# A change to a kernel

A Trainium2 kernel in raw Bass. Each change is traced through the code before it is run; then its result is given, and at the end why.

## The inputs

The reference program's inputs, by name, type and shape:

~~~text
L0_attn_x: float32 [4, 1024, 128]
L0_attn_conv_w: float32 [3, 128]
L0_attn_W_bc: float32 [128, 32]
L0_attn_b_bc: float32 [32]
L0_attn_W_dt: float32 [128, 8]
L0_attn_b_dt: float32 [8]
L0_attn_W_dtp: float32 [8, 128]
L0_attn_b_dtp: float32 [128]
L0_attn_A_log: float32 [128, 16]
L0_attn_Dcoeff: float32 [128]
L0_ffn_w_gate: float32 [352, 128]
L0_ffn_w_up: float32 [352, 128]
L0_ffn_w_down: float32 [128, 352]
~~~

## The kernel

This version passes the check below. Parts that the changes do not touch are left out, as marked.

~~~python
import concourse.bass as bass
from concourse import mybir
from contextlib import ExitStack
fp32 = mybir.dt.float32
bf16 = mybir.dt.bfloat16
u16 = mybir.dt.uint16
ALU = mybir.AluOpType
ACT = mybir.ActivationFunctionType
AX = mybir.AxisListType
BATCH, LENGTH, D = 4, 1024, 128
N = 16
RANK = 8
INNER = 352
UNIT = 512
UNITS = BATCH * LENGTH // UNIT
TILES = UNIT // 128
STATES = 4
E = 128 // STATES
QUADS = D // E
SETS = N // STATES
GROUPS = SETS * QUADS
# ... lines 22 to 24 left out
PAIRS = GROUPS // 2
SET_PAIRS = QUADS // 2
DECAYS = 3
def bank_of(unit, k):
    return 1 if unit == UNITS - 1 and k == GROUPS - 1 else (GROUPS * (unit - UNITS + 1) + k) % DECAYS
BANK_OF = [bank_of(i // GROUPS, i % GROUPS) for i in range(UNITS * GROUPS)]
BANK_FREE = [max([j + 1 for j in range(i) if BANK_OF[j] == BANK_OF[i]], default=0) for i in range(UNITS * GROUPS)]
DB = 2
# ... lines 33 to 43 left out
AT = {
    "pe x": 11, "pe conv": (13,), "pe z": 15, "pe B": (13, 1, 5, 10), "pe C": (5, 6, 8, 10),
    "pe sum": (8, 11, GROUPS, GROUPS), "pe r": 2, "pe xq": 12, "pe gate": (13, 13, 14, 14),
    "pe up": (15, 15, GROUPS, GROUPS), "pe hq": 4, "pe down": (7, 8), "act x": 12, "act window": 15,
    "act C": (4, 7, 9, 10), "act r": 0, "act r variance": 3, "act x1": 3, "act xq": 12, "act hq": 3,
    "act variance": 10, "act y": 11, "act x square": 7, "act h square": 7, "dve db": (15, 3, 7, 11), "dve dtx": 1,
    "dve tiles": (GROUPS, GROUPS, GROUPS + 1, GROUPS + 1),
    "dve x quant": {0: (4, False), 1: (5, True), 2: (5, False), 5: (9, False)},
    "dve h quant": {0: (1, False), 1: (4, False), 2: (5, True), 5: (8, False)}, "pool x norm": 3, "pool xq": 8,
    "pool h norm": 4, "pool h sum": 13, "pool h codes": 15, "pool hq": GROUPS,
# ... lines 54 to 60 stand in the diff
    return NEAR if f.first == UNITS - 2 else AT
def prep_places(u):
# ... lines 63 to 68 stand in the diff
def spread_out(t):
    return t.rearrange("p (b a) -> p b a", a=1).broadcast_to([t.shape[0], t.shape[1], BLOCK])
class Unit:
    def __init__(self, first):
        self.first = first
    def at(self, each, more=0):
        return self.first * each + more
    def nth(self, each, more=0):
        return self.first // 2 * each + more
    def beyond(self, n):
        return self.first >= n
def run(step, tail):
    for i in range(UNITS):
        step(*(Unit(i + n) if 0 <= i + n < UNITS else None for n in (2, 1, 0, -1, -2, -3)), i % 2)
    tail(*(Unit(UNITS - n) for n in (1, 2, 3)), (UNITS - 1) % 2)
def later(s, a, k, ahead, p):
    k += ahead
    unit, k, p = (s, k, p) if k < GROUPS else (a, k - GROUPS, 1 - p)
    return (unit, k, p) if unit is not None else None
class Order:
    def __init__(self, engine, semaphore, per_unit):
        self.engine, self.semaphore, self.per_unit = engine, semaphore, per_unit
    def unit(self, u):
        self.u, self.n = u, 0
    def mark(self, instruction):
        self.n += 1
# ... lines 95 to 100 stand in the diff
    x_tiles = x.rearrange("b (h q p) d -> (b h) p q d", p=128, q=TILES)
    out_tiles = out.rearrange("b (h q p) d -> (b h) p q d", p=128, q=TILES)
    x_rows = x.rearrange("b l d -> d (b l)")
    ctx = ExitStack()
    with ctx:
        ctx.enter_context(nc.allow_non_contiguous_dma(reason="small weights by column; one row of x per unit"))
        def sb(name, shape, dt=fp32):
            return ctx.enter_context(nc.sbuf_tensor(name, shape, dt))
        def pb(name, shape):
            return ctx.enter_context(nc.psum_tensor(name, shape, fp32))
        def sem(name):
            return ctx.enter_context(nc.semaphore(name))
# ... lines 113 to 115 left out
        wbc_rep = sb("wbc_rep", [128, 2, SETS, 128])
        bbc_rep = sb("bbc_rep", [128, 2, SETS])
# ... lines 118 to 121 left out
        alog = sb("alog", [128, QUADS, N])
        bbc = sb("bbc", [128, 2 * N])
        table_in = sb("table_in", [128, 2])
        aexp = sb("aexp", [128, QUADS, N])
        aneg = sb("aneg", [128, QUADS, SETS])
# ... lines 127 to 140 left out
        u_feat = [sb(f"u_feat{h}", [128, UNIT]) for h in range(2)]
        tanh_c = sb("tanh_c", [128, UNIT])
        half_taps = sb("half_taps", [128, 3])
        dtx = sb("dtx", [128, 2, UNIT])
        dt_rep = [sb(f"dt_rep{h}", [128, QUADS, 2, UNIT]) for h in range(2)]
        c_rep = [sb(f"c_rep{h}", [128, SETS, UNIT]) for h in range(2)]
        db = [sb(f"db{j}", [128, QUADS, UNIT]) for j in range(DB)]
        states = [sb("states0", [128, GROUPS, UNIT]), sb("states1", [128, ODD_STATES, UNIT])]
        product = sb("product", [128, PRODUCTS, 2, UNIT])
        conv_0 = product[:, 0, 0, :]
        wdt_t, wdtp = (states[1][0:RANK, 3, i * D:(i + 1) * D] for i in range(2))
        r_feat = sb("r_feat", [128, UNIT])
        norm_bufs = [(sb(f"var{n}", [128, TILES]), sb(f"var_eps{n}", [128, TILES]), sb(f"rstd{n}", [128, TILES]))
                     for n in range(2)]
        x1 = [sb(f"x1_{h}", [128, TILES, D]) for h in range(X1)]
        xq = sb("xq", [128, TILES, D])
        xq_t = sb("xq_t", [128, UNIT])
# ... lines 158 to 163 stand in the diff
            def __init__(self, blocks, rows):
                self.amax, self.scale, self.inv = blocks
                self.norm, self.magic, self.square = rows
        ROW = 8
        def quant_buffers(name, width):
            blocks = width // BLOCK
            lines = blocks // ROW + (blocks // ROW + 1) % 2
            return Quant([sb(f"{name}_amax", [128, lines, ROW + 1])] +
                         [sb(f"{name}_{what}", [128, lines * ROW]) for what in ("scale", "inv")],
# ... lines 173 to 200 left out
        ps_f2 = pb("ps_f2", [128, 512])
# ... lines 202 to 207 left out
        near_up = (ps_f2, ps_decay[0], ps_decay[1], ps_f2)
        last_r, last_r_twin, last_x_norm, last_scale = ps_decay[0], ps_y, ps_b, ps_y[:, 0:TILES * D // BLOCK]
        last_gate = (ps_f1, ps_b, ps_y, ps_decay[0])
        last_up = (ps_f2, ps_decay[2], ps_f2, ps_decay[2])
        last_turn = (ps_decay[1], ps_decay[2], ps_decay[2], ps_decay[1])
        last_order = (0, 1, 3, 2)
        last_down = (ps_f1, ps_f2, ps_y, ps_decay[0])
        in_bank = (0, TILES - 1)
        last_q = [tail_quant(i, last_gate[i][:, 0:INNER] if i in in_bank else tail_norm[:, i]) for i in range(TILES)]
        last_states = [states[1][:], dt_rep[0][:].rearrange("p c i t -> p (c i) t"), c_rep[0][:]]
        def groups(s, k, n):
            if s.first < UNITS - 1:
                t = states[s.first % 2]
# ... lines 221 to 226 left out
        def gate_bank(f, i):
            return near_gate[i] if f.first == UNITS - 2 else (ps_f1, ps_f2)[i % 2]
        def up_bank(f, i):
            return near_up[i] if f.first == UNITS - 2 else (ps_f1, ps_f2)[i % 2]
        taps_in = sem("taps_in")
        z_in = sem("z_in")
        vec_in = sem("vec_in")
        alog_in = sem("alog_in")
        w_in = sem("w_in")
        masks = sem("masks")
        conv_order = sem("conv_order")
        tap_diag_done = sem("tap_diag_done")
        conv_done = sem("conv_done")
# ... lines 240 to 245 stand in the diff
        z_weights = sem("z_weights")
        z_ready = sem("z_ready")
        scan_ready = sem("scan_ready")
        setup_order = sem("setup_order")
        wq_ready = sem("wq_ready")
        wt_ready = sem("wt_ready")
        wt_taken = sem("wt_taken")
        x_in = [sem(f"x_in{h}") for h in range(2)]
        halo_in = [sem(f"halo_in{h}") for h in range(2)]
# ... lines 255 to 261 left out
        dt_in = [sem(f"dt_in{c}") for c in range(QUADS)]
        b_mm = sem("b_mm")
        decay_done = sem("decay_done")
        db_done = sem("db_done")
        scan_done = sem("scan_done")
# ... lines 267 to 281 left out
        xq_evac = sem("xq_evac")
# ... lines 283 to 323 left out
        def _(sp):
            def load(a, o):
                unit = a.at(1)
                if a.beyond(2):
# ... lines 328 to 330 left out
            def load_halo(a, o):
                row = a.at(UNIT, -1 if o else UNIT)
                if a.beyond(2):
                    sp.wait_ge(sum_done, a.at(SETS, 1 - 2 * SETS))
                halo = x_feat[1][:, 0:1] if o else x_feat[0][:, UNIT + 1:UNIT + 2]
                sp.dma_start(halo, x_rows[:, bass.ds(row, 1)]).then_inc(halo_in[o], 16)
            load(Unit(0), 0)
            sp.dma_start(taps[:], conv_w.rearrange("k d -> d k")).then_inc(taps_in, 16)
            load_halo(Unit(0), 0)
# ... lines 340 to 357 left out
            load(Unit(1), 1)
            load_halo(Unit(1), 1)
            def replicate(a, o, quarters=range(QUADS)):
                sp.wait_ge(dt_out, a.at(1, 1))
                sp.wait_ge(dtx_done, a.at(1, 1))
                for c in quarters:
                    for n in range(STATES):
                        sp.dma_start(dt_rep[o][n * E:(n + 1) * E, c], dtx[c * E:(c + 1) * E]).then_inc(dt_in[c], 16)
# ... lines 366 to 379 left out
            replicate(Unit(0), 0, (0, 2, 3))
# ... lines 381 to 390 left out
            for o in range(2):
                sp.wait_ge(stored[o], 16 * (UNITS // 2 + o))
        @block.scalar
        def _(act):
            channels = a_log.rearrange("(c a e) k -> c a e k", c=QUADS, a=1)
            for c in range(QUADS):
                act.dma_start(alog[:, c, :], channels[c].broadcast_to([STATES, E, N])).then_inc(alog_in, 16)
# ... lines 398 to 403 left out
            def decay(s, k, p):
                m, c = k // QUADS, k % QUADS
                if m == 0:
                    act.wait_ge(dt_in[c], s.at(16 * STATES, 16 * STATES))
                i = s.at(GROUPS, k)
                if BANK_FREE[i]:
                    act.wait_ge(scan_done, BANK_FREE[i])
                nc.scalar.activation(ps_decay[BANK_OF[i]][:], dt_rep[p][:, c, 0, :], ACT.Exp,
                                     scale=aneg[:, c, m:m + 1]).then_inc(decay_done, 1)
            def head(a):
# ... lines 414 to 417 left out
                act.wait_ge(alog_in, 16 * QUADS)
# ... lines 419 to 421 left out
                for n in range(STATES):
                    rows = slice(n * E, (n + 1) * E)
                    nc.scalar.activation(aneg[rows], aexp[rows].rearrange("p c (m n) -> p n c m", n=STATES)[:, n],
# ... lines 425 to 428 left out
                nc.scalar.activation(dtx[:, 0, :], ps_prep[:], ACT.Softplus, bias=bz[:]).then_inc(dt_out, 1)
                act.wait_ge(dtx_done, 1)
                act.wait_ge(dt_out, 1)
                for n in range(STATES):
                    act.dma_start(dt_rep[0][n * E:(n + 1) * E, 1], dtx[E:2 * E]).then_inc(dt_in[1], 16)
# ... lines 434 to 436 left out
                act.wait_ge(scan_ready, 1 + STATES)
# ... lines 438 to 441 left out
            def c_of_first(m):
                act.wait_ge(head_c, m + 1)
                nc.scalar.activation(c_rep[0][:, m, :], ps_y[:], ACT.Identity,
                                     bias=bbc_rep[:, 1, m:m + 1]).then_inc(head_c_done, 1)
            def setup_weights(slot):
                if slot == 7:
                    act.wait_ge(wt_ready, 1)
                    nc.scalar.activation(gate_t[:], ps_f1[:, 0:INNER], ACT.Copy, scale=CODE_SCALE).then_inc(wt_taken, 1)
                    act.wait_ge(wt_ready, 2)
                    nc.scalar.activation(up_t[:], ps_f2[:, 0:INNER], ACT.Copy, scale=CODE_SCALE).then_inc(wt_taken, 1)
                if slot == 10:
                    act.wait_ge(wt_ready, 3)
                    for j, (_, rows) in enumerate(CHUNKS):
                        nc.scalar.activation(down_t[0:rows, j, :], ps_f1[0:rows, j * D:(j + 1) * D], ACT.Copy,
                                             scale=CODE_SCALE / HIDDEN_SCALE).then_inc(wt_taken, 1)
            def x_of(a, o):
                act.wait_ge(prep_mm, a.at(PREP_MM, 1))
                if a.beyond(2):
                    act.wait_ge(sum_done, a.at(SETS, 1 - 2 * SETS))
                nc.scalar.activation(x_feat[o][:, 1:UNIT + 1], ps_prep[:], ACT.Copy).then_inc(prep_evac, 1)
# ... lines 462 to 469 stand in the diff
                    act.wait_ge(dt_in[c], a.at(16 * STATES))
                act.wait_ge(prep_mm, a.at(PREP_MM, 3))
                nc.scalar.activation(dtx[:, 0, :], ps_prep[:], ACT.Softplus, bias=bz[:]).then_inc(dt_out, 1)
                nc.scalar.activation(ps_prep[:], ps_prep[:], ACT.Softplus, bias=bz[:]).then_inc(dt_done, 1)
            def c_of(a, o, m):
                act.wait_ge(prep_mm, a.at(PREP_MM, 4 + m))
                if m == 0 and a.beyond(2):
                    act.wait_ge(product_done, a.at(PAIRS, -PAIRS))
                nc.scalar.activation(c_rep[o][:, m, :], ps_prep[:], ACT.Identity,
                                     bias=bbc_rep[:, 1, m:m + 1]).then_inc(prep_evac, 1)
            def silu_of(f, i):
                act.wait_ge(gate_mm, f.at(2 + TILES, 3 + i))
                if i == 0 and f.beyond(1):
# ... lines 483 to 498 left out
            def variance(u, n, tile, out=None):
                if u.beyond(1):
# ... lines 501 to 505 left out
            def rstd_of(u, n):
                var, log_var, rstd = norm_bufs[n]
                act.wait_ge(var_done[n], u.at(1, 1))
                nc.scalar.activation(log_var[:], var[:], ACT.Ln, bias=eps[:, 0:1]).then_inc(ln_done[n], 1)
# ... lines 510 to 513 left out
            def gate(f, slot):
                if slot == AT["act r"]:
                    act.wait_ge(sum_done, f.at(SETS, SETS))
                    nc.scalar.activation(r_feat[:], ps_y[:], ACT.Copy).then_inc(res_done, 1)
                if slot == AT["act xq"]:
                    act.wait_ge(gate_mm, f.at(2 + TILES, 2))
                    nc.scalar.activation(xq_t[:], ps_f1[:], ACT.Copy).then_inc(xq_evac, 1)
                if f.first == UNITS - 2 and slot == NEAR["act tables"]:
                    tables(SILU)
                if f.first == UNITS - 2 and 0 <= slot - NEAR["act tiles"] < TILES:
                    silu_of(f, slot - NEAR["act tiles"])
            def x1_of(f):
                act.wait_ge(rstd_done[0], f.at(1, 1))
                if f.beyond(X1):
                    act.wait_ge(down_mm, f.at(4, 4 - 4 * X1))
                for i in range(TILES):
                    last = nc.scalar.activation(x1[f.first % X1][:, i, :], r_tile(i), ACT.Copy,
                                                scale=norm_bufs[0][2][:, i:i + 1])
                last.then_inc(x1_done, 1)
            def square_x(f, norm):
                act.wait_ge(x_norm_done, f.at(1, 1))
                if f.beyond(1):
# ... lines 536 to 541 left out
            def down(h, o, slot, bank, rstd_here=False, out=None):
                for j in range(len(CHUNKS)):
                    if slot == AT["act hq"] + j:
                        rows = CHUNKS[j][1]
                        act.wait_ge(down_mm, h.at(4, 1 + j))
                        nc.scalar.activation(hq_t[0:rows, j, :], bank[0:rows, :], ACT.Copy).then_inc(hq_evac, 1)
# ... lines 548 to 554 left out
            def normalised(h, o, tile, n=1, uses=0):
                act.wait_ge(rstd_done[n], h.at(1, 1 + uses))
                if h.beyond(2):
                    act.wait_ge(stored[o], h.nth(16))
                for i in range(TILES):
                    last = nc.scalar.activation(
                        y_out[o][:, i * D:(i + 1) * D], tile(i), ACT.Copy, scale=norm_bufs[n][2][:, i:i + 1])
                last.then_inc(y_done, 1)
            def step(b, a, s, f, g, h, p):
                first = not s.beyond(1)
                for k in range(GROUPS):
# ... lines 566 to 571 stand in the diff
                        if k == FIRST["act x"]:
                            x_of(a, 1 - p)
                        if k == FIRST["act window"]:
                            window(a, 1 - p, None)
                        setup_weights(k)
                    if f is not None:
                        gate(f, k)
                    if f is not None and k == AT["act r variance"]:
                        act.wait_ge(gate_mm, f.at(2 + TILES, 1))
                        variance(f, 0, r_tile)
# ... lines 582 to 586 left out
                    if h is not None:
                        down(h, 1 - p, k, ps_f2, True)
                    if a is not None:
                        for m, slot in enumerate(prep_places(a)["act C"]):
# ... lines 591 to 598 left out
            def tail(f, g, h, p):
# ... lines 600 to 623 left out
                def finish(n):
                    var, log_var, rstd = (t[:, 2 * n:2 * n + 2] for t in norm_bufs[0])
                    act.wait_ge(last_var, 2 * n + 2)
                    nc.scalar.activation(log_var, var, ACT.Ln, bias=eps[:, 0:1]).then_inc(last_ln, 1)
# ... lines 628 to 638 left out
                act.wait_ge(sum_done, f.at(SETS, SETS))
# ... lines 640 to 648 left out
                for i in range(TILES):
                    last = nc.scalar.activation(x1[f.first % X1][:, i, :], r_of_last(i), ACT.Copy,
# ... lines 651 to 654 left out
                nc.scalar.activation(xq_t[:], last_r[:], ACT.Copy).then_inc(xq_evac, 1)
# ... lines 656 to 680 left out
            head(Unit(0))
            run(step, tail)
        @block.gpsimd
        def _(pool):
# ... lines 685 to 690 left out
            pool.wait_ge(masks, 4)
            order_x, order_h = Order(pool, x_code_order, POOL_CODES), Order(pool, h_code_order, POOL_CODES)
            def times_c(s, j, p):
                pool.wait_ge(scan_done, s.at(GROUPS, 2 * j + 2))
                if j % SET_PAIRS == 0 and not s.beyond(1):
                    pool.wait_ge(head_c_done, j // SET_PAIRS + 1)
                elif j == 0:
                    pool.wait_ge(prep_evac, s.at(PREP_EVAC, PREP_EVAC))
                if j % SET_PAIRS == 0 and (s.beyond(1) or j >= PRODUCTS):
# ... lines 700 to 705 stand in the diff
                nc.gpsimd.tensor_tensor(var_eps[:], var[:], eps[:], ALU.add).then_inc(norm_order, 1)
                pool.wait_ge(norm_order, 1)
                nc.gpsimd.tensor_tensor(rstd[:], var_eps[:], power[:], ALU.pow).then_inc(rstd_done[0], 1)
            def code_sum(order, u, b, width, magic_done):
                order.unit(u)
                pool.wait_ge(magic_done, u.at(1, 1))
                order.mark(nc.gpsimd.tensor_tensor(b.norm[:, 0:width], b.norm[:, 0:width], b.magic[:, 0:width], ALU.add))
            def code_sub(order, b, width):
                order.need()
                order.mark(nc.gpsimd.tensor_tensor(b.magic[:, 0:width], b.norm[:, 0:width], b.magic[:, 0:width],
                                                   ALU.subtract))
            def gate(f, slot):
                if slot == AT["pool x norm"]:
                    pool.wait_ge(x_inv_done, f.at(1, 1))
                    nc.gpsimd.tensor_tensor(blocked(qx.norm[:]), blocked(flat(x1[f.first % X1][:])),
                                            spread_out(qx.inv[:, 0:TILES * D // BLOCK]), ALU.mult).then_inc(x_norm_done, 1)
                if slot == AT["pool xq"]:
# ... lines 723 to 725 left out
                    if f.beyond(1):
                        pool.wait_ge(gate_mm, f.at(2 + TILES, 2 - 2 - TILES))
                    nc.gpsimd.tensor_tensor(blocked(flat(xq[:])), blocked(qx.magic[:, 0:TILES * D]),
                                            spread_out(qx.scale[:, 0:TILES * D // BLOCK]), ALU.mult).then_inc(xq_done, 1)
            def quant(g, slot):
                if slot == AT["pool h norm"]:
                    pool.wait_ge(h_inv_done, g.at(1, 1))
                    nc.gpsimd.tensor_tensor(blocked(qh.norm[:]), blocked(flat(hidden[:])),
                                            spread_out(qh.inv[:]), ALU.mult).then_inc(h_norm_done, 1)
                if slot == AT["pool h sum"]:
                    code_sum(order_h, g, qh, TILES * INNER, h_magic_done)
                if slot == AT["pool h codes"]:
                    code_sub(order_h, qh, TILES * INNER)
                if slot == AT["pool hq"]:
                    order_h.need()
                    if g.beyond(1):
                        pool.wait_ge(down_mm, g.at(4, -1))
                    nc.gpsimd.tensor_tensor(blocked(flat(hq[:])), blocked(qh.magic[:]),
# ... lines 744 to 749 stand in the diff
                        quant(g, k)
                    if a is None and k == GROUPS - 1 and AT["pool hq"] >= GROUPS:
                        quant(g, AT["pool hq"])
                    if h is not None:
                        quant(h, k + GROUPS)
                    if f is not None:
                        gate(f, k)
            def tail(f, g, h, p):
                def normalise(i):
                    pool.wait_ge(last_inv, i)
                    nc.gpsimd.tensor_tensor(blocked(last_q[i].norm), blocked(hidden[:, i, :]),
                                            spread_out(last_q[i].inv), ALU.mult).then_inc(last_norm, 1)
                def code(i):
                    q = last_q[i]
                    order_last.unit(Unit(i - 1))
# ... lines 765 to 769 left out
                    nc.gpsimd.tensor_tensor(blocked(tail_hq[:, i]), blocked(q.magic), spread_out(q.scale),
                                            ALU.mult).then_inc(last_hq, 1)
# ... lines 772 to 782 left out
            def head():
# ... lines 784 to 789 left out
                nc.gpsimd.tensor_tensor(blocked(wquant), blocked(norm), spread_out(qh.scale[:, 0:WCOLS // BLOCK]),
                                        ALU.mult).then_inc(wq_ready, 1)
# ... lines 792 to 794 left out
        def _(dve):
            setup = Order(dve, setup_order, 0)
            codes = Order(dve, code_order, 0)
            codes.unit(Unit(0))
            order_g = Order(dve, gate_order, DVE_GATE)
            order_q = Order(dve, quant_order, DVE_QUANT)
            setup.unit(Unit(0))
# ... lines 802 to 809 left out
            nc.vector.tensor_scalar(half_taps[:], taps[:], 0.5, None, ALU.mult).then_inc(conv_order, 1)
            nc.vector.tensor_scalar(center[:], ident[:], 1.0 / D, None, ALU.subtract)
            nc.vector.tensor_reduce(out=gather[:], in_=ident[:].rearrange("p (n e) -> p e n", n=STATES),
# ... lines 813 to 815 left out
            nc.vector.tensor_scalar(conv_0, x_feat[0][:, 1:UNIT + 1], half_taps[:, 1:2], None,
                                    ALU.mult).then_inc(conv_order, 1)
            dve.wait_ge(conv_order, 2)
            nc.vector.scalar_tensor_tensor(out=conv_0, in0=x_feat[0][:, 0:UNIT], scalar=half_taps[:, 0:1], in1=conv_0,
                                           op0=ALU.mult, op1=ALU.add).then_inc(conv_order, 1)
            dve.wait_ge(conv_order, 3)
            dve.wait_ge(halo_in[0], 16)
            nc.vector.scalar_tensor_tensor(out=conv_0, in0=x_feat[0][:, 2:UNIT + 2], scalar=half_taps[:, 2:3], in1=conv_0,
                                           op0=ALU.mult, op1=ALU.add).then_inc(conv_done, 1)
# ... lines 825 to 829 left out
            nc.vector.scalar_tensor_tensor(out=u_feat[0][:], in0=tanh_c[:], scalar=1.0, in1=conv_0,
                                           op0=ALU.add, op1=ALU.mult).then_inc(u_done, 1)
            dve.wait_ge(vec_in, 16 * 3)
            for n in range(STATES):
                rows = slice(n * E, (n + 1) * E)
                setup.mark(nc.vector.tensor_copy(bbc_rep[rows].rearrange("p k m -> p (k m)"),
                                                 bbc[rows].rearrange("p (q n) -> p n q", n=STATES)[:, n]))
            for i in range(2):
                nc.vector.tensor_copy(
                    wbc_rep[:, i].rearrange("p m (n e) -> p (m n) e", n=STATES),
# ... lines 840 to 842 left out
            nc.vector.tensor_scalar(skip_diag[:], ident[:], dskip1[:], None, ALU.mult).then_inc(selectors, 1)
# ... lines 844 to 847 left out
            def quant_op(n, src, dst, b, width, twice=1.0):
# ... lines 849 to 860 left out
                if n == 1 and wide:
                    return nc.vector.tensor_scalar(b.scale[:].rearrange("p (a r) -> p a r", r=ROW), b.amax[:, :, 0:ROW],
                                                   1.0 / (6.0 * TIE_DOWN), 1e-12 * twice, ALU.mult, ALU.max)
                if n == 1 and b.square is not None:
                    return nc.vector.tensor_scalar(b.scale.rearrange("p (a r) -> p a r", a=TAIL_ROWS), b.amax,
                                                   1.0 / (6.0 * TIE_DOWN), 1e-12 * twice, ALU.mult, ALU.max)
                if n == 1:
                    return nc.vector.tensor_scalar(b.scale[:, 0:blocks], amax[:, 0:blocks], 1.0 / (6.0 * TIE_DOWN),
                                                   1e-12 * twice, ALU.mult, ALU.max)
                if n == 2:
                    return nc.vector.reciprocal(b.inv[:, 0:blocks], b.scale[:, 0:blocks])
                if n == 3:
                    return nc.vector.tensor_tensor(blocked(norm), blocked(src), spread_out(b.inv[:, 0:blocks]),
                                                   ALU.mult)
# ... lines 875 to 877 left out
                if n == 5:
                    return nc.vector.tensor_scalar(magic, magic, 1.0, MAGIC, ALU.max, ALU.mult)
# ... lines 880 to 887 left out
                return nc.vector.tensor_tensor(blocked(dst), blocked(norm), spread_out(b.scale[:, 0:blocks]),
                                               ALU.mult)
            def head():
                dve.wait_ge(dt_out, 1)
                nc.vector.tensor_tensor(dtx[:, 1, :], dtx[:, 0, :], x_feat[0][:, 1:UNIT + 1], ALU.mult).then_inc(dtx_done, 1)
                for i in range(3):
                    last = nc.vector.tensor_scalar(tap_diag[:, i], ident[:], taps[:, i:i + 1], None, ALU.mult)
# ... lines 895 to 899 left out
                    if n < 5:
                        setup.mark(last)
                    else:
                        last.then_inc(w_magic_done, 1)
            def half_times_b(part):
                cs = slice(2 * part, 2 * part + 2)
                dve.wait_ge(b_mm, 1)
                for c in range(QUADS)[cs]:
                    dve.wait_ge(dt_in[c], 16 * STATES)
                nc.vector.scalar_tensor_tensor(
# ... lines 910 to 916 stand in the diff
                if s.beyond(1) or m >= DB:
                    dve.wait_ge(scan_done, s.at(GROUPS, QUADS * (m - DB + 1)))
                nc.vector.scalar_tensor_tensor(
                    out=db[m % DB][:], in0=over(ps_b[:], QUADS), scalar=bbc_rep[:, 0, m:m + 1], in1=dt_rep[p][:, :, 1, :],
                    op0=ALU.add, op1=ALU.mult).then_inc(db_done, 1)
            def scan(s, k, p):
                ring = states[p].shape[1]
                if s.first == UNITS - 1 and k >= ring:
                    if k == ring + 2 * QUADS:
                        dve.wait_ge(product_done, s.at(PAIRS))
                elif p == 1 and k >= ring:
                    dve.wait_ge(product_done, s.at(PAIRS, (k - ring) // 2 + 1))
                elif s.beyond(2):
                    dve.wait_ge(product_done, s.at(PAIRS, (k - ring - GROUPS) // 2 + 1))
                dve.wait_ge(decay_done, s.at(GROUPS, k + 1))
# ... lines 932 to 938 stand in the diff
                    initial=states[0][:, k, UNIT - 1:UNIT] if p else 0.0,
                    op0=ALU.mult, op1=ALU.add).then_inc(scan_done, 1)
            def dtx_of(a, o):
                dve.wait_ge(dt_done, a.at(1))
                for c in range(QUADS):
                    dve.wait_ge(dt_in[c], a.at(16 * STATES))
                nc.vector.tensor_tensor(dtx[:, 1, :], ps_prep[:], x_feat[o][:, 1:UNIT + 1],
                                        ALU.mult).then_inc(dtx_done, 1)
            def gate(f, slot, early):
                src = flat(x1[f.first % X1][:])
                for n in [n for n, place in AT["dve x quant"].items() if place == (slot, early)]:
                    if n == 0:
                        order_g.unit(f)
                        dve.wait_ge(x1_done, f.at(1, 1))
                        if f.beyond(1):
                            dve.wait_ge(xq_done, f.at(1))
                    elif n == 5:
                        dve.wait_ge(x_square_done, f.at(1, 1))
                        if f.beyond(1):
# ... lines 958 to 963 left out
                    elif n == 5:
# ... lines 965 to 968 left out
                for i in [i for i, place in enumerate(places(f)["dve tiles"]) if place == slot and not early]:
                    dve.wait_ge(silu_done, f.at(TILES, i + 1))
                    dve.wait_ge(up_mm, f.at(TILES, i + 1))
                    nc.vector.tensor_tensor(hidden[:, i, :], hidden[:, i, :], up_bank(f, i)[:, 0:INNER],
                                            ALU.mult).then_inc(hidden_done, 1)
            def quant(g, slot, early):
                for n in [n for n, place in AT["dve h quant"].items() if place == (slot, early)]:
# ... lines 976 to 978 left out
                    elif n == 5:
# ... lines 980 to 982 left out
                    if n == 1 and g.beyond(1):
# ... lines 984 to 987 left out
                    elif n == 5:
# ... lines 989 to 992 left out
            def times_last_c(s, k):
                j = k // 2
                dve.wait_ge(scan_done, s.at(GROUPS, k + 1))
                dve.wait_ge(prep_evac, s.at(PREP_EVAC, PREP_EVAC))
                dve.wait_ge(sum_done, s.at(SETS, (j - PRODUCTS) // SET_PAIRS + 1))
                nc.vector.scalar_tensor_tensor(
                    out=product[:, j % PRODUCTS, k % 2, :], in0=ps_prep[:], scalar=bbc_rep[:, 1, SETS - 1:SETS],
                    in1=groups(s, k, 1)[:, 0, :],
                    op0=ALU.add, op1=ALU.mult).then_inc(last_product, 1)
            def step(b, a, s, f, g, h, p):
                first = not s.beyond(1)
                for k in range(GROUPS):
                    if k == 2 and first:
                        half_times_b(1)
                    if k == 4 and first:
                        times_b(s, 1, p)
# ... lines 1009 to 1015 stand in the diff
                    for early in (True, False):
                        if not early and s is not None:
                            scan(s, k, p)
                        if g is not None:
                            gate(g, k + GROUPS, early)
                            quant(g, k, early)
                        if f is not None:
                            gate(f, k, early)
                    if a is not None and k == prep_places(a)["dve dtx"]:
                        dtx_of(a, 1 - p)
            def tail(f, g, h, p):
# ... lines 1027 to 1042 left out
                def norm_of_x():
# ... lines 1044 to 1052 left out
                    nc.vector.tensor_tensor(blocked(last_x_norm[:]), blocked(last_r_twin[:]), spread_out(x_inv),
                                            ALU.mult).then_inc(x_norm_done, 1)
                    dve.wait_ge(x_norm_done, f.at(1, 1))
                    lines_of_x = D * TILES // BLOCK // ROW
                    codes.mark(nc.vector.tensor_scalar(
                        last_scale.rearrange("p (a r) -> p a r", r=ROW), qx.amax[:, 0:lines_of_x, 0:ROW],
                        1.0 / (6.0 * TIE_DOWN), 1e-12, ALU.mult, ALU.max))
                def codes_of_x():
# ... lines 1061 to 1065 left out
                    codes.mark(nc.vector.tensor_tensor(
# ... lines 1067 to 1069 left out
                        ALU.mult))
# ... lines 1071 to 1077 left out
                    nc.vector.tensor_tensor(blocked(flat(xq[:])), blocked(last_x_norm[:]), spread_out(x_scale),
                                            ALU.mult).then_inc(xq_done, 1)
                def held(i):
                    return last_q[i].norm if i in in_bank else hidden[:, i, :]
                def hidden_of_last(i):
                    dve.wait_ge(last_silu, i + 1)
                    dve.wait_ge(last_up_mm, i + 1)
                    nc.vector.tensor_tensor(held(i), hidden[:, i, :], last_up[i][:, 0:INNER],
                                            ALU.mult).then_inc(last_hidden, 1)
# ... lines 1087 to 1111 left out
                times_last_c(f, GROUPS - 1)
# ... lines 1113 to 1136 left out
        def _(pe):
            pe.wait_ge(masks, 2)
            def head(a):
# ... lines 1140 to 1149 left out
                nc.tensor.matmul(ps_prep[:], wz[:], u_feat[0][:], start=True, stop=True).then_inc(prep_mm, PREP_MM - 1)
                pe.wait_ge(selectors, 1)
                spread_b(a, 0, 0)
                for m in range(3):
                    c_of_first(m)
            def c_of_first(m):
                if m:
                    pe.wait_ge(head_c_done, m)
                nc.tensor.matmul(ps_y[:], wbc_rep[:, 1, m], u_feat[0][:], start=True, stop=True).then_inc(head_c, 1)
            def setup_weights(slot):
# ... lines 1160 to 1165 stand in the diff
                                                       wquant[0:rows, (i * 3 + j) * D:(i * 3 + j + 1) * D],
                                                       ident[0:rows, 0:rows])
                        last.then_inc(wt_ready, 1)
                if slot == 9:
                    pe.wait_ge(wt_taken, 1)
                    for j, (start, rows) in enumerate(CHUNKS):
                        last = nc.tensor.matmul(ps_f1[0:rows, j * D:(j + 1) * D],
                                                wquant[:, 6 * D + start:6 * D + start + rows], center[:],
                                                start=True, stop=True)
                    last.then_inc(wt_ready, 1)
            def sum_states(s, m, p):
                if m == 0 and s.beyond(1):
                    pe.wait_ge(res_done, s.at(1))
                elif m == 0:
                    pe.wait_ge(head_c_done, SETS)
                pe.wait_ge(product_done, s.at(PAIRS, (m + 1) * SET_PAIRS))
                if m == 0:
                    for c in range(QUADS):
                        nc.tensor.matmul(ps_y[c * E:(c + 1) * E, :], skip_diag[:, c * E:(c + 1) * E],
                                         x_feat[p][:, 1:UNIT + 1], start=True, stop=False)
                for c in range(QUADS):
                    last = nc.tensor.matmul(ps_y[c * E:(c + 1) * E, :], gather[:],
                                            product[:, (m * SET_PAIRS + c // 2) % PRODUCTS, c % 2, :],
                                            start=False, stop=(m == SETS - 1))
                last.then_inc(sum_done, 1)
            def prep(a, o, slot):
                at = prep_places(a)
                if slot == at["pe x"]:
                    pe.wait_ge(x_in[o], a.nth(16, 16))
                    pe.wait_ge(prep_evac, a.at(PREP_EVAC))
                    if not a.beyond(2):
# ... lines 1197 to 1210 left out
                        last.then_inc(prep_mm, 1)
                if slot == at["pe z"]:
                    pe.wait_ge(u_done, a.at(1, 1))
                    nc.tensor.matmul(ps_prep[:], wz[:], u_feat[o][:], start=True, stop=True).then_inc(prep_mm, 1)
            def c_of(a, o, m):
                if m == 0:
                    pe.wait_ge(dtx_done, a.at(1, 1))
                else:
                    pe.wait_ge(prep_evac, a.at(PREP_EVAC, 1 + m))
# ... lines 1220 to 1227 stand in the diff
                    if f.beyond(1):
                        pe.wait_ge(hidden_done, f.at(TILES, -1))
                    else:
                        pe.wait_ge(wt_taken, 5)
                    for i in range(TILES):
                        last = nc.tensor.matmul(ps_f1[:, i * D:(i + 1) * D], r_feat[:, i * 128:(i + 1) * 128],
                                                center[:], start=True, stop=True)
                    last.then_inc(gate_mm, 1)
                if f.first == UNITS - 2 and places(f)["pe xq"] - 4 <= slot < places(f)["pe xq"]:
# ... lines 1237 to 1244 left out
                if f.first == UNITS - 2:
# ... lines 1246 to 1253 left out
            def gate_of(f, i):
                if i == 0:
                    pe.wait_ge(xq_evac, f.at(1, 1))
                elif i > 1:
                    pe.wait_ge(silu_done, f.at(TILES, i - 1))
                elif f.beyond(2):
                    pe.wait_ge(y_done, f.at(1, -1))
                elif f.beyond(1):
                    pe.wait_ge(hidden_done, f.at(TILES))
                nc.tensor.matmul((ps_f1, ps_f2)[i % 2][:, 0:INNER], xq_t[:, i * 128:(i + 1) * 128], gate_t[:],
                                 start=True, stop=True).then_inc(gate_mm, 1)
            def up_of(f, i):
                pe.wait_ge(*((silu_done, f.at(TILES, 3 + i)) if i < 2 else (hidden_done, f.at(TILES, i - 1))))
                nc.tensor.matmul((ps_f1, ps_f2)[i % 2][:, 0:INNER], xq_t[:, i * 128:(i + 1) * 128], up_t[:],
                                 start=True, stop=True).then_inc(up_mm, 1)
            def unread(bank, n):
                for _ in range(n):
# ... lines 1271 to 1277 stand in the diff
                pe.wait_ge(*gate_free)
                nc.tensor.matmul(near_gate[i][:, 0:INNER], xq_t[:, i * 128:(i + 1) * 128], gate_t[:],
                                 start=True, stop=True).then_inc(gate_mm, 1)
            def near_up_of(f, i):
                before_last = UNITS * GROUPS - GROUPS
                up_free = ((y_done, f.at(1, -1)), (scan_done, before_last + 13), (scan_done, before_last + 16),
                           (hidden_done, f.at(TILES, 1)))[i]
                pe.wait_ge(*up_free)
                nc.tensor.matmul(near_up[i][:, 0:INNER], xq_t[:, i * 128:(i + 1) * 128], up_t[:],
                                 start=True, stop=True).then_inc(up_mm, 1)
# ... lines 1288 to 1293 left out
            def down(h, slot, bank, bank_free=None, turned=0):
                for j, (start, rows) in enumerate(CHUNKS):
                    if slot == AT["pe hq"] + j:
                        if j == 0:
                            pe.wait_ge(hq_done, h.at(1, 1))
                        elif j > turned:
# ... lines 1300 to 1306 left out
                if slot in AT["pe down"]:
# ... lines 1308 to 1311 left out
                    for i in range(n * each, (n + 1) * each):
                        last = project(bank, slice(i * D, (i + 1) * D), x1[h.first % X1][:, i, :],
                                       lambda j, rows: hq_t[0:rows, j, i * 128:(i + 1) * 128])
                    if i == TILES - 1:
                        last.then_inc(down_mm, 1)
            def step(b, a, s, f, g, h, p):
                first = not s.beyond(1)
                for k in range(GROUPS):
                    if g is not None:
                        gate(g, k + GROUPS)
                    if first and k == 1:
                        c_of_first(3)
                    if first and k == 2:
                        spread_b(s, 1, p)
                    for m, slot in enumerate(AT["pe B"]):
# ... lines 1327 to 1333 stand in the diff
                        if slot == GROUPS + k and f is not None and (m == SETS - 1 or f.first < UNITS - 1):
                            sum_states(f, m, 1 - p)
                    if first:
                        setup_weights(k)
                        prep(a, 1 - p, k)
                    if f is not None:
                        gate(f, k)
                    if h is not None:
                        down(h, k, ps_f2, (hidden_done, g.at(TILES, TILES)) if k == AT["pe hq"] else None)
                    if a is not None:
                        for m, slot in enumerate(prep_places(a)["pe C"]):
# ... lines 1345 to 1348 left out
                    if a is None and k == GROUPS - 1:
                        near_gate_of(f, 2)
                        near_gate_of(f, 3)
                        sum_states(s, SETS - 2, p)
            def tail(f, g, h, p):
                def sum_of_last():
                    m = SETS - 1
                    for c in range(QUADS):
# ... lines 1357 to 1361 left out
                def r_of_last():
                    pe.wait_ge(res_done, f.at(1, 1))
                    pe.wait_ge(hidden_done, g.at(TILES, 2))
                    for bank in (last_r_twin, last_r):
                        if bank is last_r:
                            down(h, AT["pe hq"], ps_prep, (last_product, QUADS))
# ... lines 1368 to 1377 left out
                def gate_of_last(i):
                    gate_free = ((silu_done, f.at(TILES)), (xq_done, f.at(1, 1)), (xq_done, f.at(1, 1)),
                                 (xq_evac, f.at(1, 1)))[i]
                    if i == 0:
                        pe.wait_ge(xq_evac, f.at(1, 1))
                    pe.wait_ge(*gate_free)
# ... lines 1384 to 1401 left out
                def project_tile(i):
# ... lines 1403 to 1405 left out
                    project(last_down[i], slice(0, D), x1[f.first % X1][:, i, :],
# ... lines 1407 to 1443 left out
            head(Unit(0))
# ... lines 1445 to 1462 left out
~~~

## The check

Each version is built for the chip and then run in the instruction-level simulator with its race detector on. The run must end, and the outputs must be finite and agree with the reference within bounds. A version can fail by a data race, a semaphore race, a deadlock, NaN or inf, wrong values, a read of memory that it has not written, or a refusal by the build. The simulator fills memory that was never written with NaN and refuses most reads of bytes that still belong to an earlier tile.

## Change 1, to the kernel above

~~~diff
--- before.py
+++ after.py
@@ -54,7 +54,7 @@
 }
 FIRST = {**AT,
     "pe x": 0, "pe conv": (1, 2), "pe z": 3, "pe C": (7, 9, 10, 11), "act x": 0, "act window": 4,
-    "act C": (7, 8, 9, 11), "dve dtx": 6,
+    "act C": (7, 8, 9, 11), "dve dtx": 8,
 }
 NEAR = {**AT, "pe xq": 12, "pe tiles": 13, "act tables": 14, "act tiles": 14, "dve tiles": (16, 17, 18, 19)}
 def places(f):
@@ -63,6 +63,8 @@
     return FIRST if u.first == 1 else AT
 DVE_GATE, DVE_QUANT = 2, 2
 POOL_CODES = 2
+POOL_SET, POOL_UNITS = 2, 2
+POOL_AT = {"pe": (3, 2), "act": (4, 2), "pool": (3, 3)}
 PREP_MM, PREP_EVAC = 3 + SETS, 1 + SETS
 def blocked(t):
     return t.rearrange("p (b k) -> p b k", k=BLOCK)
@@ -95,6 +97,8 @@
         return instruction.then_inc(self.semaphore, 1)
     def need(self, n=None):
         self.engine.wait_ge(self.semaphore, self.u.at(self.per_unit, self.n if n is None else n))
+def spreads(u, m):
+    return u.at(SETS, m + 1) - min(u.first, POOL_UNITS) - (u.first < POOL_UNITS and m >= POOL_SET)
 def over(t, n):
     return t.rearrange("p (a t) -> p a t", a=1).broadcast_to([t.shape[0], n, t.shape[1]])
 def build(nc, x, conv_w, w_bc, b_bc, w_dt, b_dt, w_dtp, b_dtp, a_log, dcoeff, w_gate, w_up, w_down, out):
@@ -158,6 +162,7 @@
         hidden = sb("hidden", [128, TILES, INNER])
         hq = sb("hq", [128, TILES, INNER])
         hq_t = sb("hq_t", [128, 3, UNIT])
+        pool_b = hq_t[:, 1, :]
         squares = [t.rearrange("p (q d) -> p q d", q=TILES) for t in (r_feat[:], hq_t[:, 0, :])]
         y_out = [sb(f"y_out{h}", [128, TILES * D]) for h in range(2)]
         class Quant:
@@ -240,6 +245,9 @@
         head_c = sem("head_c")
         head_c_done = sem("head_c_done")
         db_half = sem("db_half")
+        pool_b_mm = sem("pool_b_mm")
+        pool_b_done = sem("pool_b_done")
+        pool_db = sem("pool_db")
         w_magic_done = sem("w_magic_done")
         w_code_order = sem("w_code_order")
         selectors = sem("selectors")
@@ -462,8 +470,16 @@
             def u_of(a, o):
                 act.wait_ge(prep_mm, a.at(PREP_MM, 2))
                 if a.beyond(2):
-                    act.wait_ge(b_mm, a.at(SETS, -SETS))
+                    act.wait_ge(b_mm, spreads(Unit(a.first - 2), SETS - 1))
+                if POOL_UNITS >= a.first - 1 >= 1:
+                    act.wait_ge(pool_b_mm, a.first - 1)
                 nc.scalar.activation(u_feat[o][:], ps_prep[:], ACT.Silu).then_inc(u_done, 1)
+            def b_for_pool(s):
+                act.wait_ge(pool_b_mm, s.at(1, 1))
+                if s.beyond(1):
+                    act.wait_ge(pool_db, s.at(1))
+                nc.scalar.activation(pool_b, ps_f2[:], ACT.Identity,
+                                     bias=bbc_rep[:, 0, POOL_SET:POOL_SET + 1]).then_inc(pool_b_done, 1)
             def dt_of(a):
                 act.wait_ge(dtx_done, a.at(1))
                 for c in range(QUADS):
@@ -566,6 +582,8 @@
                     at = later(s, a, k, AHEAD, p)
                     if at:
                         decay(*at)
+                    if s.first < POOL_UNITS and k == POOL_AT["act"][s.first]:
+                        b_for_pool(s)
                     if first:
                         if k == 0:
                             c_of_first(3)
@@ -700,6 +718,13 @@
                     pool.wait_ge(sum_done, s.at(SETS, (j - PRODUCTS) // SET_PAIRS + 1))
                 nc.gpsimd.tensor_tensor(product[:, j % PRODUCTS], groups(s, 2 * j, 2),
                                         over(c_rep[p][:, j // SET_PAIRS, :], 2), ALU.mult).then_inc(product_done, 1)
+            def times_b(s, p):
+                for c in range(QUADS):
+                    pool.wait_ge(dt_in[c], s.at(16 * STATES, 16 * STATES))
+                pool.wait_ge(pool_b_done, s.at(1, 1))
+                pool.wait_ge(scan_done, s.at(GROUPS, QUADS * (POOL_SET - DB + 1)))
+                nc.gpsimd.tensor_tensor(db[POOL_SET % DB][:], over(pool_b, QUADS), dt_rep[p][:, :, 1, :],
+                                        ALU.mult).then_inc(pool_db, 1)
             def norm_of(f):
                 var, var_eps, rstd = norm_bufs[0]
                 pool.wait_ge(var_done[0], f.at(1, 1))
@@ -744,6 +769,8 @@
                                             spread_out(qh.scale[:]), ALU.mult).then_inc(hq_done, 1)
             def step(b, a, s, f, g, h, p):
                 for k in range(GROUPS):
+                    if s.first < POOL_UNITS and k == POOL_AT["pool"][s.first]:
+                        times_b(s, p)
                     if s is not None and k % 2 and (a is not None or k < GROUPS - QUADS):
                         times_c(s, k // 2, p)
                     if g is not None:
@@ -910,7 +937,7 @@
                     out=db[0][:, cs], in0=over(ps_b[:], 2), scalar=bbc_rep[:, 0, 0:1], in1=dt_rep[0][:, cs, 1, :],
                     op0=ALU.add, op1=ALU.mult).then_inc(db_done if part else db_half, 1)
             def times_b(s, m, p):
-                dve.wait_ge(b_mm, s.at(SETS, m + 1))
+                dve.wait_ge(b_mm, spreads(s, m))
                 if m == 0:
                     for c in range(QUADS):
                         dve.wait_ge(dt_in[c], s.at(16 * STATES, 16 * STATES))
@@ -932,7 +959,9 @@
                 if k < 2 and not s.beyond(1):
                     dve.wait_ge(db_half, 1)
                 else:
-                    dve.wait_ge(db_done, s.at(SETS, k // QUADS + 1))
+                    if k // QUADS >= POOL_SET and s.first < POOL_UNITS:
+                        dve.wait_ge(pool_db, s.at(1, 1))
+                    dve.wait_ge(db_done, spreads(s, k // QUADS))
                 nc.vector.tensor_tensor_scan(
                     out=groups(s, k, 1)[:, 0, :], data0=ps_decay[BANK_OF[s.at(GROUPS, k)]][:],
                     data1=db[k // QUADS % DB][:, k % QUADS, :],
@@ -1009,7 +1038,7 @@
                     for m, slot in enumerate(AT["dve db"]):
                         if k == slot and m == 0 and a is not None:
                             times_b(a, 0, 1 - p)
-                        if k == slot and m > (1 if first else 0):
+                        if k == slot and m > (1 if first else 0) and not (s.first < POOL_UNITS and m == POOL_SET):
                             times_b(s, m, p)
                     if a is None and k > GROUPS - QUADS:
                         times_last_c(s, k - 1)
@@ -1160,6 +1189,7 @@
                 if slot == 6:
                     pe.wait_ge(wq_ready, 1)
                     pe.wait_ge(z_ready, 2)
+                    pe.wait_ge(pool_b_done, 1)
                     for i, bank in enumerate((ps_f1, ps_f2)):
                         for j, (start, rows) in enumerate(CHUNKS):
                             last = nc.tensor.transpose(bank[:, start:start + rows],
@@ -1220,8 +1250,13 @@
                 nc.tensor.matmul(ps_prep[:], wbc_rep[:, 1, m], u_feat[o][:], start=True, stop=True).then_inc(prep_mm, 1)
             def spread_b(u, m, o):
                 if u.beyond(1) or m:
-                    pe.wait_ge(db_done, u.at(SETS, m))
+                    pe.wait_ge(db_done, spreads(u, m) - 1)
                 nc.tensor.matmul(ps_b[:], wbc_rep[:, 0, m], u_feat[o][:], start=True, stop=True).then_inc(b_mm, 1)
+            def b_for_pool(s, o):
+                if s.beyond(1):
+                    pe.wait_ge(wt_taken, 2)
+                nc.tensor.matmul(ps_f2[:], wbc_rep[:, 0, POOL_SET], u_feat[o][:],
+                                 start=True, stop=True).then_inc(pool_b_mm, 1)
             def gate(f, slot):
                 if slot == AT["pe r"]:
                     pe.wait_ge(res_done, f.at(1, 1))
@@ -1271,7 +1306,7 @@
                     nc.tensor.matmul(bank[:, 0:INNER], ident[:], gate_t[:], start=True, stop=True)
             def near_gate_of(f, i):
                 before_last = UNITS * GROUPS - GROUPS
-                gate_free = ((xq_evac, f.at(1, 1)), (db_done, UNITS * SETS), (scan_done, before_last + 15),
+                gate_free = ((xq_evac, f.at(1, 1)), (db_done, UNITS * SETS - POOL_UNITS), (scan_done, before_last + 15),
                              (silu_done, f.at(TILES, 1)))[i]
                 if i == 0:
                     pe.wait_ge(xq_evac, f.at(1, 1))
@@ -1327,7 +1362,12 @@
                         if slot == k and m == 0 and a is not None:
                             spread_b(a, m, 1 - p)
                         if slot == k and m > (1 if first else 0):
-                            spread_b(s, m, p)
+                            if s.first >= POOL_UNITS:
+                                spread_b(s, m, p)
+                            elif m == POOL_SET:
+                                spread_b(s, m + 1, p)
+                    if s.first < POOL_UNITS and k == POOL_AT["pe"][s.first]:
+                        b_for_pool(s, p)
                     for m, slot in enumerate(AT["pe sum"]):
                         if slot == k:
                             sum_states(s, m, p)
~~~

### Trace

1. The diff in order, with UNITS = 8, SETS = 4, QUADS = 4, GROUPS = 16.
- FIRST: "dve dtx" moves from slot 6 to slot 8 for unit 1's preparation.
- New constants POOL_SET = 2, POOL_UNITS = 2, POOL_AT.
- `spreads(u, m)`: the new count for `b_mm` and `db_done`.
- `pool_b = hq_t[:, 1, :]`, [128, 512] fp32, an alias with no new space.
- Semaphores `pool_b_mm`, `pool_b_done`, `pool_db`.
- ACT `u_of`: new waits before u_feat is overwritten. ACT `b_for_pool`: ps_f2 to pool_b.
- ACT step calls `b_for_pool` at slot 4 (unit 0) and slot 2 (unit 1).
- Pool `times_b`: writes db[0] from pool_b and dt_rep. It is called at k = 3 for both units.
- DVE `times_b` and `scan`: waits recounted, with a `pool_db` wait added. The DVE step skips m = 2 for units 0 and 1.
- PE `setup_weights` slot 6 waits on `pool_b_done`. `spread_b` is recounted, and `b_for_pool` writes ps_f2. `near_gate_of` waits for `UNITS * SETS - POOL_UNITS`. The step's spread_b dispatch is rewritten.

2. Values of `spreads`. Unit 0 gives 1, 2, 2, 3 for m = 0..3. Unit 1 has base 4 - 1 = 3, giving 4, 5, 5, 6. Unit 2 has base 8 - 2 = 6, giving 7, 8, 9, 10. Unit 7 ends at 32 - 2 = 30, which equals `UNITS * SETS - POOL_UNITS`. The formula assumes three spreads (m = 0, 1, 3) in each of units 0 and 1, and four afterwards.

3. Operand legality. The Pool `tensor_tensor` reads pool_b and dt_rep and writes db[0], all SBUF. The Trainium skill (PSUM page) bars GpSimd from PSUM, and ACT's copy out of ps_f2 respects that. The matmul writes [128, 512] fp32, exactly one 2 KiB bank. Legal.

4. Does unit 0's PE write to ps_f2 at k = 3 meet an earlier user? Setup slot 6 waits `z_ready` 2 before using ps_f1 and ps_f2, so the head may hold something there; those head lines are left out. `b_for_pool` has no wait of its own when s is unit 0. PE has however passed `pe.wait_ge(head_c_done, m)` with m = 3 at k = 1. ACT signals that only after its Softplus with `bias=bz[:]`, which needs the setup product. An ordering through ACT is likely, but the deciding lines are left out.

5. Unit 0 after that write. ACT k = 4 waits `pool_b_mm` 1, writes pool_b and raises `pool_b_done` to 1. PE slot 6 waits `pe.wait_ge(pool_b_done, 1)` before transposing into ps_f2. This closes the bank's reuse.

6. db[0] in unit 0. Pool waits `scan_done` for 4 * (2 - 2 + 1) = 4, so scans 0..3 have finished with db[0]. Scans 8..11 wait `pool_db` 1. Unit 1's m = 0 on DVE waits `scan_done` 16 + 4 * (0 - 2 + 1) = 12 before rewriting db[0]. Closed.

7. PE and DVE counts in unit 0. `spread_b(0, 0)` raises b_mm to 1. At k = 2, `spread_b(s, 1, p)` waits db_done 1 and raises b_mm to 2. At k = 5 the entry m = 2 takes `elif m == POOL_SET` and issues `spread_b(s, 3)`, which waits db_done 2 and raises b_mm to 3. At k = 10, m = 3 issues nothing. DVE `times_b(0, 1)` at k = 4 raises db_done to 2. `times_b(0, 3)` at k = 11 waits b_mm 3 and raises db_done to 3. Consistent.

8. The moved dtx. PE slot 7 waits `dtx_done` for unit 1, which DVE now issues after scan 8. Scan 8 needs `pool_db` 1, which depends on PE k = 3 and ACT k = 4, both before those engines' slot 7 waits. It also needs decay 8, issued ahead by AHEAD, whose value is left out. Any AHEAD of at least 1 suffices for ACT stopped at slot 7. No cycle is shown here.

9. Unit 1's first spread. During step 0 at k = 13, `spread_b(a, m, 1 - p)` runs with m = 0. It waits db_done 4 - 1 = 3 and raises b_mm to 4. DVE at k = 15 runs `times_b(a, 0, 1 - p)`, waiting b_mm 4, and db_done becomes 4.

10. Step 1, s = unit 1. Here `first = not s.beyond(1)` is False, so `m > (1 if first else 0)` admits m = 1, 2, 3 at slots 1, 5, 10. At k = 1, m = 1, the inner test `if s.first >= POOL_UNITS` is 1 >= 2, false. Then `elif m == POOL_SET` is 1 == 2, false, so nothing is issued. Is `spread_b(1, 1)` issued elsewhere? The other printed call for m = 1 is under `if first and k == 2`, also false here. In unit 0 that separate call covered m = 1, but in unit 1 nothing does.

11. DVE in step 1. At k = 3, m = 1 passes `m > 0` and `not (s.first < POOL_UNITS and m == POOL_SET)`. `times_b(s, 1, p)` therefore runs and waits `b_mm` >= `spreads(1, 1)` = 5. The value is 4.

12. Can PE's next spread supply the 5? At k = 5, m = 2 issues `spread_b(s, 3, p)`. It first executes `pe.wait_ge(db_done, spreads(u, m) - 1)` = 6 - 1 = 5. db_done is 4, and only `times_b(1, 1)` on DVE can make it 5. DVE waits for b_mm 5, which only this PE matmul or a later one gives. PE cannot pass its own wait in program order. The two wait on each other.

13. Does another engine release it? `b_for_pool` increments `pool_b_mm`, not `b_mm`, and Pool's `times_b` increments `pool_db`, not `db_done`. Neither helps. Scan 4 of unit 1 would wait `db_done` 5 as well.

14. Remaining places. u_feat[0] is overwritten for unit 2 only after b_mm 3 and `pool_b_mm` 1, and u_feat[1] for unit 3 after b_mm 6 and `pool_b_mm` 2. pool_b is rewritten in unit 1 only after `pool_db` 1. ps_f2 in unit 1 waits `wt_taken` 2, ACT's second weight copy. hq_t slot 1 is next written by `down` at i = 3, long after Pool's read. These hold.

15. Weighing. The missing spread of set 1 in unit 1 stops DVE at slot 3 and PE at slot 5 on every schedule. The only earlier risk is the ps_f2 reuse in unit 0, which depends on unprinted head lines and seems ordered through `head_c_done`. The forecast is a deadlock between `b_mm` and `db_done` in unit 1.

Verdict before the run: it deadlocks (chance of passing: 3 in 100).

### Result

The version deadlocked.

~~~text
DeadlockException: Deadlock detected!
simulate(): machine quiescent with 21 timeline(s) still parked — deadlock:
  Core 0: DVE waits for PE, PE waits for DVE.
  Core 0: DVE is stuck at I-1720 (EventSemaphore, just before kernel.py:946): b_mm (Sem140) is 4 and must be >= 5. PE I-2717 (Matmult, kernel.py:1254) would add 1, but PE is stuck at it; 24 more instructions would add to it.
  Core 0: PE is stuck at I-2717 (Matmult, kernel.py:1254): db_done (Sem142) is 4 and must be >= 5. DVE I-1721 (TensorScalarPtr, kernel.py:946) would add 1, but comes 1 instruction after I-1720, where DVE is stuck; 25 more instructions would add to it.
  Core 0: PL is stuck at I-1286 (TensorTensor, kernel.py:726): scan_done (Sem143) is 19 and must be >= 
~~~

## Trying a fix

Step 10 found it: unit 1's set 1 spread is issued nowhere. DVE waits for b_mm 5 at 4, while PE's set 3 spread waits for db_done 5 at 4. The totals agree: 4+1+25 reaches 30 for db_done, but 4+1+24 leaves b_mm at 29. PE must issue that spread.

~~~diff
--- before.py
+++ after.py
@@ -1363,5 +1363,5 @@
                             spread_b(a, m, 1 - p)
                         if slot == k and m > (1 if first else 0):
-                            if s.first >= POOL_UNITS:
+                            if s.first >= POOL_UNITS or m < POOL_SET:
                                 spread_b(s, m, p)
                             elif m == POOL_SET:
~~~

At k = 1 of step 1 PE waits for db_done 4, already given, and raises b_mm to 5. DVE's set 1 product then gives db_done 5, PE's set 3 spread gives b_mm 6, and both totals end at 30. Unit 0 is unchanged, since its loop admits only m above 1. The remaining risk is a race on hq_t or ps_f2 in later steps, whose guards partly stand in left-out lines; the printed ones look sufficient. Chance of passing: 86 in 100.

The patched version passed the check.

The run confirms that both counts now reach what their waits ask and that no race shows in the simulator; the patched version was not run on a chip. The patch cures the fault: it restores a matmul that the counts already included, and the only wait that comes with it is the one inside `spread_b`, for db_done 4, which protects `ps_b` until the product of set 0 has read it. Pool keeps set 2 of units 0 and 1, so nothing of the change is given up. The guards on `hq_t` and `ps_f2` in left-out lines were not traced one by one.

## Why change 1 failed

A wait for at least a count can end only if the program issues that many increments without needing the waiter to go on. Before the change, `spread_b(s, m, p)` ran for every m that the slot test admitted, so the count `u.at(SETS, m + 1)` matched the calls. The Trainium skill's page on debugging hangs lists unsatisfiable semaphore waits as a cause of hangs, so a chip would hang too (not run).

The trace in hindsight. The forecast was right. Step 10 decided it, and steps 11 and 12 gave the two waits. Step 4 called the order "likely" on left-out head lines, and step 8 relied on the left-out value of AHEAD. Step 14 closed the rewrite of `hq_t` slot 1 with "long after", which names no wait. The patched version keeps those places and passed with the race detector on. That settles them for the simulator only.

To carry over. When one set is taken out of a per-unit sequence and its calls are re-dispatched by unit and set, list which calls each special unit really issues and compare the list with the new count formula. Do this most carefully for the second special unit, which lacks the first unit's separate calls.
